# A change to a kernel

A Trainium2 kernel in raw Bass. Each change is traced through the code before it is run; then its result is given, and at the end why.

## The inputs

The reference program's inputs, by name, type and shape:

~~~text
x: float32 [32, 128, 128]
ctx_1024: float32 [32, 128, 128]
L0_attn_ddlerp_w: float32 [128, 128]
L0_attn_mix_r: float32 [128]
L0_attn_mix_k: float32 [128]
L0_attn_mix_v: float32 [128]
L0_attn_mix_g: float32 [128]
L0_attn_mix_w: float32 [128]
L0_attn_r_w: float32 [128, 128]
L0_attn_k_w: float32 [128, 128]
L0_attn_v_w: float32 [128, 128]
L0_attn_g_w: float32 [128, 128]
L0_attn_w_w: float32 [128, 128]
L0_attn_out_w: float32 [128, 128]
L0_attn_gn_weight: float32 [128]
L0_attn_gn_bias: float32 [128]
L0_xattn_wq_w: float32 [128, 1024]
L0_xattn_wq_b: float32 [1024]
L0_xattn_wk_w: float32 [128, 1024]
L0_xattn_wk_b: float32 [1024]
L0_xattn_wv_w: float32 [128, 1024]
L0_xattn_wv_b: float32 [1024]
L0_xattn_mk: float32 [1, 128, 1024]
L0_xattn_mv: float32 [1, 128, 1024]
L0_xattn_wo_w: float32 [1024, 128]
L0_xattn_wo_b: float32 [128]
L0_ffn_router_w: float32 [8, 128]
L0_ffn_w1: float32 [8, 512, 128]
L0_ffn_b1: float32 [8, 512]
L0_ffn_w2: float32 [8, 128, 512]
L0_ffn_b2: float32 [8, 128]
L1_attn_mask: int32 [2, 256]
L1_attn_Wq: float32 [128, 128]
L1_attn_Wk: float32 [128, 128]
L1_attn_Wv: float32 [128, 128]
L1_attn_gq: float32 [8]
L1_attn_bq: float32 [8]
L1_attn_gk: float32 [8]
L1_attn_bk: float32 [8]
L1_attn_Wo: float32 [128, 128]
L1_attn_bo: float32 [128]
L1_xattn_W_proj: float32 [128, 128]
L1_xattn_b_proj: float32 [128]
L1_ffn_weight: float32 [128, 128]
L1_ffn_bias: float32 [128]
L1_ffn_delta_w: float32 [128, 4]
L1_ffn_delta_act: float32 [1]
~~~

## The kernel

This version passes the check below. Parts that the changes do not touch are left out, as marked.

~~~python
from contextlib import ExitStack
import concourse.bass as bass
from concourse import mybir
F32 = mybir.dt.float32
BF16 = mybir.dt.bfloat16
U32 = mybir.dt.uint32
I32 = mybir.dt.int32
ALU = mybir.AluOpType
ACT = mybir.ActivationFunctionType
AX = mybir.AxisListType
D = 128
T = 128
SEQS = 32
GS = 4
GROUPS = SEQS // GS
N = GS * T
H = 16
DH = D // H
DK = 64
MEM = 128
KEYS = T + MEM
E = 8
F = 512
# ... lines 24 to 36 left out
KEPT_SEMS = ("ld_a", "ld_b", "ld_m")
SEMS = (
    "su_set", "su_dve", "su_act", "su_pe",
    "in_x", "in_ctx", "in_ctxT", "in_ctP", "st_r", "st_v", "rep_r0", "rep_r1", "rep_v0", "rep_v1", "st_out",
    "ln_st", "ln_mv", "ln_ve", "ln_rs",
# ... lines 42 to 51 stand in the diff
)
def decoder(nc, d):
    ctx = ExitStack()
    with ctx:
        def sb(name, shape, dt=F32):
            return ctx.enter_context(nc.sbuf_tensor(name, shape, dt))
        S = {n: ctx.enter_context(nc.semaphore(n)) for n in SEMS}
# ... lines 59 to 63 left out
        P = ctx.enter_context(nc.psum_tensor("P", [128, 8, 512], F32))
        ident = sb("ident", [128, 128])
# ... lines 66 to 75 left out
        wq = sb("wq", [128, H * DK])
# ... lines 77 to 79 left out
        bqs = sb("bqs", [128, 8])
# ... lines 81 to 84 left out
        rw = sb("rw", [128, E])
# ... lines 86 to 88 left out
        b2 = sb("b2", [E, 128])
# ... lines 90 to 99 left out
        xin = sb("xin", [128, GS, 128])
# ... lines 101 to 104 left out
        xT = sb("xT", [128, N])
# ... lines 106 to 112 left out
        QT, KT, V = big1, big2, big3
        Vt = V[:, :, :].rearrange("p a n -> p (a n)").rearrange("p (b n) -> p b n", b=GS)
        hT = big1[:, :, :].rearrange("p (e c) n -> p e c n", e=2)
        R8, KV = big2, big3
# ... lines 117 to 131 left out
        lg = sb("lg", [128, GS, E])
        g_gt = sb("g_gt", [128, GS, E, E])
        g_eq = sb("g_eq", [128, GS, E, E])
        rank = sb("rank", [128, GS, E])
        lse = sb("lse", [128, GS])
        gate = sb("gate", [128, GS, E])
        gT = sb("gT", [E, N])
# ... lines 139 to 146 left out
        xnA = lerp[:, 0, :].rearrange("p (b n) -> p b n", b=GS)
        xTb = lerp[:, 2, :]
# ... lines 149 to 153 left out
        def link(eng, ins):
            dve_steps[0] += 1
            ins.then_inc(S["dve"], 1)
            eng.wait_ge(S["dve"], dve_steps[0])
        def quantise_parts(eng, dst, src, n, factor):
# ... lines 159 to 163 left out
            def scale():
# ... lines 165 to 174 left out
            def spacing():
# ... lines 176 to 181 left out
            def rounding():
                link(eng, nc.vector.scalar_tensor_tensor(out=v[2], in0=v[1], scalar=0.5 * ROUND, in1=v[0],
                                                         op0=ALU.mult, op1=ALU.add))
                link(eng, nc.vector.scalar_tensor_tensor(out=v[0], in0=v[1], scalar=-0.5 * ROUND, in1=v[2],
                                                         op0=ALU.mult, op1=ALU.add))
                return nc.vector.tensor_tensor(o, v[0], bcast(sc, 2, BLK), ALU.mult)
            return scale, spacing, rounding
        def quantise(eng, dst, src, n, factor):
            scale, spacing, rounding = quantise_parts(eng, dst, src, n, factor)
# ... lines 191 to 193 left out
        def ln_heads(dve, s, seqs, src):
            k = s % 2
            for b in seqs:
                nc.vector.bn_stats(st[:, k, b, :], src[:, b, :]).then_inc(S["ln_st"], 1)
            for b in seqs:
                dve.wait_ge(S["ln_st"], GS * s + b + 1)
                nc.vector.bn_aggr(mvs[:, k, b, :], st[:, k, b, :]).then_inc(S["ln_mv"], 1)
            for b in seqs:
                dve.wait_ge(S["ln_mv"], GS * s + b + 1)
                nc.vector.tensor_scalar(ve[:, k, b:b + 1], mvs[:, k, b, 1:2], LN_EPS, None, ALU.add)\
                  .then_inc(S["ln_ve"], 1)
# ... lines 205 to 209 left out
        def ln_tails(dve, s, seqs, src, dst, done):
            k = s % 2
            for b in seqs:
                dve.wait_ge(S["ln_rs"], GS * s + b + 1)
                nc.vector.tensor_scalar(dst[:, b, :], src[:, b, :], mvs[:, k, b, 0:1], rstd[:, k, b:b + 1],
                                        ALU.subtract, ALU.mult).then_inc(S[done], 1)
        ALL = range(GS)
# ... lines 217 to 243 left out
        def xn_transposes(pe, stage, bank):
            pe.wait_ge(S[stage + "_xn"], GS)
            for b in range(GS):
                m = nc.tensor.transpose(P[:, bank, b * T:(b + 1) * T], xn[:, b, :], ident[:, :])
            m.then_inc(S[stage + "_xtp"], 1)
        def xn_channel(act, stage, bank, dst):
            act.wait_ge(S[stage + "_xtp"], 1)
            nc.scalar.copy(dst, P[:, bank, :]).then_inc(S[stage + "_xt"], 1)
# ... lines 252 to 255 left out
        def a_use(pe, u):
            pe.wait_ge(S["a_read"], u)
        def a_tensor_norm(pe):
            pe.wait_ge(S["a_xn"], GS)
            for b in range(GS):
                m = nc.tensor.transpose(a_bank(0)[:, b * T:(b + 1) * T], xnA[:, b, :], ident[:, :])
            m.then_inc(S["a_pe"], 1)
        def a_tensor_dd(pe):
            pe.wait_ge(S["a_read"], 1)
            nc.tensor.matmul(a_bank(1), wA[:, 0, :], XS[:, :, 0:T], start=True, stop=True).then_inc(S["a_pe"], 1)
        def a_tensor_mix(pe, i):
            a_use(pe, 2 + i)
            pe.wait_ge(S["a_lerp"], i + 1)
            nc.tensor.matmul(a_bank(2 + i), wA[:, 1 + i, :], lerp[:, i, :], start=True,
                             stop=True).then_inc(S["a_pe"], 1)
        def a_tensor_g(pe):
            a_use(pe, 6)
            pe.wait_ge(S["a_lerp"], 5)
            for b in range(GS):
                m = nc.tensor.matmul(a_bank(6)[:, b * T:(b + 1) * T], lerp[:, 4, b * T:(b + 1) * T],
                                     wA[:, 5, :], start=True, stop=True)
            m.then_inc(S["a_pe"], 1)
        def a_tensor_o(pe):
            a_use(pe, 7)
            pe.wait_ge(S["a_o"], 1)
# ... lines 281 to 283 left out
            m.then_inc(S["a_pe"], 1)
        def a_tensor_og(pe):
            a_use(pe, 8)
            pe.wait_ge(S["a_og"], 1)
            for b in range(GS):
                m = nc.tensor.transpose(a_bank(8)[:, b * T:(b + 1) * T], aw[:, 4, b * T:(b + 1) * T],
                                        ident[:, :])
            m.then_inc(S["a_pe"], 1)
        def a_tensor_out(pe):
            pe.wait_ge(S["a_read"], 9)
            for b in range(GS):
                m = nc.tensor.matmul(a_bank(9)[:, b * T:(b + 1) * T], aw[:, 5, b * T:(b + 1) * T],
                                     wA[:, 6, :], start=True, stop=True)
            m.then_inc(S["a_pe"], 1)
        def a_got(act, u):
            act.wait_ge(S["a_pe"], u + 1)
        def a_scalar_norm(act):
            a_got(act, 0)
            nc.scalar.copy(XS[:, :, 1:T + 1], b3(a_bank(0))).then_inc(S["a_read"], 1)
        def a_scalar_dd(act):
            a_got(act, 1)
            nc.scalar.activation(aw[:, 0, :], a_bank(1), ACT.Tanh).then_inc(S["a_read"], 1)
            act.wait_ge(S["a_read"], 2)
            nc.scalar.activation(aw[:, 1, :], aw[:, 0, :], ACT.Tanh, scale=0.5).then_inc(S["a_th"], 1)
        def a_scalar_r(act):
            a_got(act, 2)
            nc.scalar.copy(aw[:, 2, :], a_bank(2)).then_inc(S["a_read"], 1)
        def a_scalar_v(act):
            a_got(act, 3)
            nc.scalar.copy(aw[:, 6, :], a_bank(3)).then_inc(S["a_read"], 1)
        def a_scalar_k(act):
            a_got(act, 4)
            nc.scalar.copy(aw[:, 0, :], a_bank(4)).then_inc(S["a_read"], 1)
        def a_scalar_w(act):
            a_got(act, 5)
            nc.scalar.activation(aw[:, 1, :], a_bank(5), ACT.Tanh, scale=0.5).then_inc(S["a_read"], 1)
        def a_scalar_g(act):
            a_got(act, 6)
            nc.scalar.activation(aw[:, 4, :], a_bank(6), ACT.Tanh, scale=0.5).then_inc(S["a_g"], 1)
            nc.scalar.copy(aw[:, 5, :], a_bank(6)).then_inc(S["a_read"], 1)
        def a_scalar_o(act):
            a_got(act, 7)
            nc.scalar.copy(aw[:, 7, :], a_bank(7)).then_inc(S["a_read"], 1)
        def a_scalar_og(act):
            a_got(act, 8)
            nc.scalar.copy(aw[:, 5, :], a_bank(8)).then_inc(S["a_read"], 1)
        def a_sync(sp, beside_b):
            sp.wait_ge(S["a_read"], 3)
            sp.dma_start(d["scr_r"], aw[:, 2, :]).then_inc(S["st_r"], 16)
            sp.wait_ge(S["a_read"], 4)
# ... lines 334 to 336 left out
            for half in range(2):
                rows = slice(4 * half, 4 * half + 4)
                sp.wait_ge(S["st_v"], 16)
                sp.dma_start(KV[:, rows, :],
                             bcast(d["scr_v"].rearrange("(h j) n -> h j n", j=DH)[:, rows, :]
                                   .rearrange("h j n -> h (j n)"), 1, DH)).then_inc(S[f"rep_v{half}"], 16)
                sp.wait_ge(S["st_r"], 16)
# ... lines 344 to 364 stand in the diff
            link(dve, nc.vector.tensor_tensor(b3(aw[:, 3, :]), XS[:, :, 1:T + 1], XS[:, :, 0:T], ALU.subtract))
        def a_vector_base(dve):
            dve.wait_ge(S["a_th"], 1)
            link(dve, nc.vector.tensor_scalar(aw[:, 4, :], aw[:, 1, :], -0.5, 0.5, ALU.mult, ALU.add))
            link(dve, nc.vector.tensor_tensor(aw[:, 3, :], aw[:, 3, :], aw[:, 4, :], ALU.mult))
            link(dve, nc.vector.tensor_tensor(b3(aw[:, 4, :]), XS[:, :, 1:T + 1], b3(aw[:, 3, :]), ALU.subtract))
        def a_vector_mix(dve, lo, hi):
            for i in range(lo, hi):
                nc.vector.scalar_tensor_tensor(out=lerp[:, i, :], in0=aw[:, 3, :], scalar=mix[:, i:i + 1],
                                               in1=aw[:, 4, :], op0=ALU.mult, op1=ALU.add).then_inc(S["a_lerp"], 1)
        def a_vector_decay(dve):
            dve.wait_ge(S["a_read"], 6)
            link(dve, nc.vector.tensor_scalar(aw[:, 1, :], aw[:, 1, :], 0.5 * EXP_MHALF, 0.5 * EXP_MHALF,
                                              ALU.mult, ALU.add))
            nc.vector.memset(b3(aw[:, 1, :])[:, :, 0:1], 0.0).then_inc(S["a_dec"], 1)
            dve.wait_ge(S["a_dec"], 1)
        def a_vector_silu(dve):
            dve.wait_ge(S["a_read"], 7)
            link(dve, nc.vector.tensor_scalar(aw[:, 4, :], aw[:, 4, :], 0.5, 0.5, ALU.mult, ALU.add))
            link(dve, nc.vector.tensor_tensor(aw[:, 5, :], aw[:, 5, :], aw[:, 4, :], ALU.mult))
        def a_vector_scan(dve, j):
            dve.wait_ge(S["a_kv"], j + 1)
            nc.vector.tensor_tensor_scan(KV[:, j, :], aw[:, 1, :], KV[:, j, :], 0.0, ALU.mult,
                                         ALU.add).then_inc(S["a_scan"], 1)
        def a_vector_sr(dve, j):
            dve.wait_ge(S["a_scan"], j + 1)
# ... lines 391 to 398 stand in the diff
            else:
                link(dve, m)
        def a_vector_norm(dve):
            dve.wait_ge(S["a_read"], 8)
            o4 = aw[:, 7, :].rearrange("p (b g c) -> p b g c", b=GS, c=DH)
            w4 = aw[:, 2, :].rearrange("p (b g c) -> p b g c", b=GS, c=DH)
            dve.wait_ge(S["st_r"], 16)
            link(dve, head_norm(dve, o4, w4, o4, H, GN_EPS))
            link(dve, nc.vector.tensor_tensor(b3(aw[:, 7, :]), b3(aw[:, 7, :]), bcast(gnw[:, :], 1, GS), ALU.mult))
            link(dve, nc.vector.tensor_tensor(b3(aw[:, 7, :]), b3(aw[:, 7, :]), bcast(gnb[:, :], 1, GS), ALU.add))
            nc.vector.tensor_tensor(aw[:, 4, :], aw[:, 7, :], aw[:, 5, :], ALU.mult).then_inc(S["a_og"], 1)
        def a_vector_out(dve):
            dve.wait_ge(S["a_pe"], 10)
            nc.vector.tensor_tensor(xin[:, :, :], xin[:, :, :], b3(a_bank(9)), ALU.add).then_inc(S["a_x"], 1)
        B_UNITS = 4 * GS
        LAG_PT, LAG_PV = 2, 3
        def b_ring_order():
            order = []
            for i in range(B_UNITS + LAG_PV):
                if i >= LAG_PV:
                    u = i - LAG_PV
                    if u % 4 == 0 and u >= 4:
                        order.append(("wo", u // 4 - 1))
                    order.append(("pv", u))
# ... lines 423 to 459 stand in the diff
                b, half = c // 2, c % 2
                dve.wait_ge(S["b_vp"], 1 + c if c < 3 else c - 2 + before)
                nc.vector.tensor_tensor(Vt[:, b, half * 512:(half + 1) * 512], P[:, VB[c], :],
                                        bv[:, half * 512:(half + 1) * 512], ALU.add).then_inc(S["b_v"], 1)
# ... lines 464 to 470 stand in the diff
                else:
# ... lines 472 to 480 stand in the diff
                    pe.wait_ge(S["b_exp"], i - 1)
                for cc in range(2):
                    for hh in range(2):
                        bank = P[:, 2 * (i % 2) + hh, :]
                        rows = slice(64 * hh, 64 * hh + 64)
                        q = QT[rows, c0 + cc, b * T:(b + 1) * T]
                        nc.tensor.matmul(bank[:, cc * KEYS:cc * KEYS + T], q, KT[rows, c0 + cc, b * T:(b + 1) * T],
                                         start=True, stop=True)
                        m = nc.tensor.matmul(bank[:, cc * KEYS + T:(cc + 1) * KEYS], q, mkT[rows, c0 + cc, :],
                                             start=True, stop=True)
                m.then_inc(S["b_s"], 1)
            def transposes(i):
                pe.wait_ge(S["b_norm"], i + 1)
                if i == 0:
                    pe.wait_ge(S["b_v"], 3)
# ... lines 496 to 529 left out
            for i in range(B_UNITS + LAG_PV):
# ... lines 531 to 537 left out
                if i >= LAG_PV:
                    values(u)
                if i in beside:
                    beside[i]()
            project(GS - 1)
# ... lines 543 to 554 stand in the diff
                    if i >= 3:
                        act.wait_ge(S["b_pt"], i - 2)
                    for h in range(4):
                        e = nc.scalar.activation(pr[:, i % 3, h * KEYS:(h + 1) * KEYS],
                                                 P[:, 2 * (i % 2) + h // 2, (h % 2) * KEYS:(h % 2 + 1) * KEYS],
                                                 ACT.Exp, bias=nm[:, i % 3, h:h + 1],
                                                 accum_out=rs[:, i % 3, h:h + 1])
                    e.then_inc(S["b_exp"], 1)
                if i >= LAG_PT:
# ... lines 564 to 567 left out
                    nc.scalar.copy(ptS[:, u % 2, :], P[:, 4:6, :].rearrange("p a n -> p (a n)"))\
                      .then_inc(S["b_pts"], 1)
                if i in beside:
                    beside[i]()
        def b_vector(dve, s, prev, nxt):
# ... lines 573 to 600 stand in the diff
            def row_max(i):
                dve.wait_ge(S["b_s"], i + 1)
# ... lines 603 to 633 left out
            for i in range(B_UNITS + LAG_PV):
# ... lines 635 to 638 left out
                if c_pending:
                    ln_tails(dve, s["C"], [c_pending.pop()], x, xn, "c_xn")
                if i >= LAG_PV:
# ... lines 642 to 644 left out
                if i in beside:
                    beside[i]()
            read_ring(todo.pop(0))
# ... lines 648 to 660 stand in the diff
                    if n >= 4:
                        pe.wait_ge(S["c_h"], n - 3)
                    nc.tensor.matmul(P[:, n % 4, :], w1[:, n, :], xT[:, :], start=True, stop=True)\
                      .then_inc(S["c_w1"], 1)
            def down(e):
                pe.wait_ge(S["c_h"], FC * (e + 1))
                if e >= 2:
                    pe.wait_ge(S["c_acc"], e - 1)
                for b in range(GS):
                    bank = b if e == E - 1 else 4 + e % 2
                    for c in range(FC):
                        m = nc.tensor.matmul(P[:, bank, b * T:(b + 1) * T], hT[:, e % 2, c, b * T:(b + 1) * T],
# ... lines 673 to 709 stand in the diff
                    act.wait_ge(S["c_w1"], n + 1)
                    if e >= 2:
                        act.wait_ge(S["c_w2"], e - 1)
                    nc.scalar.activation(hT[:, e % 2, c, :], P[:, n % 4, :], ACT.Gelu,
                                         bias=b1[:, n:n + 1]).then_inc(S["c_h"], 1)
# ... lines 715 to 730 stand in the diff
            dve.wait_ge(S["c_lg"], 1)
            link(dve, nc.vector.tensor_copy(lg[:, :, :], P[:, 5, 0:GS * E].rearrange("p (b e) -> p b e", e=E)))
            other, own = bcast(lg[:, :, :], 2, E), bcast(lg[:, :, :], 3, E)
# ... lines 734 to 737 left out
            link(dve, nc.vector.tensor_reduce(gate[:, :, :], g_gt[:, :, :, :], AX.X, ALU.add))
            link(dve, nc.vector.tensor_scalar(gate[:, :, :], gate[:, :, :], 1.5, None, ALU.is_lt))
            link(dve, nc.vector.tensor_tensor(rank[:, :, :], gate[:, :, :], lg[:, :, :], ALU.mult))
            link(dve, nc.vector.tensor_reduce(lse[:, :], rank[:, :, :], AX.X, ALU.add))
            nc.vector.scalar_tensor_tensor(out=lg[:, :, :], in0=bcast(lse[:, :], 2, E), scalar=-0.5,
                                           in1=lg[:, :, :], op0=ALU.mult, op1=ALU.add).then_inc(S["c_thin"], 1)
# ... lines 744 to 754 stand in the diff
                    dve.wait_ge(S["c_acc"], e)
                for b in range(GS):
                    m = nc.vector.scalar_tensor_tensor(out=x[:, b, :], in0=P[:, 4 + e % 2, b * T:(b + 1) * T],
                                                       scalar=gate[:, b, e:e + 1], in1=x[:, b, :],
                                                       op0=ALU.mult, op1=ALU.add)
                m.then_inc(S["c_acc"], 1)
# ... lines 761 to 794 stand in the diff
                dve.wait_ge(S["a_x"], 1)
                layer_norm(dve, s["B"], xin, xn, "b_xn")
            add(6)
            dve.wait_ge(S["c_acc"], E - 1)
            for b in range(GS):
                dve.wait_ge(S["c_w2"], E + b)
                nc.vector.scalar_tensor_tensor(out=x[:, b, :], in0=P[:, b, b * T:(b + 1) * T],
                                               scalar=gate[:, b, E - 1:E], in1=x[:, b, :],
                                               op0=ALU.mult, op1=ALU.add).then_inc(S["c_acc"], 1)
                dve.wait_ge(S["c_acc"], E + b)
# ... lines 805 to 813 left out
        def h_tensor(pe, nxt):
            def scores(i):
                e, n, r = i // D_UNITS, i // 2, i % 2
                b = n % GS
                rows = slice(64 * r, 64 * r + 64)
# ... lines 819 to 864 left out
            for i in range(H_UNITS + LAG_PV):
                if i < H_UNITS:
                    scores(i)
                u = i - LAG_PV
                if u % 2 == 0 and u >= 2:
                    project(u // 2 - 1)
                if 0 <= i - LAG_PT < H_UNITS:
# ... lines 872 to 886 stand in the diff
                    u = i - LAG_PT
# ... lines 888 to 890 left out
                    nc.scalar.copy(ptS[:, u % 2, :], P[:, 4:6, :].rearrange("p a n -> p (a n)"))\
# ... lines 892 to 902 left out
        def h_vector(dve, s, nxt):
# ... lines 904 to 932 left out
            for i in range(H_UNITS + LAG_PV):
# ... lines 934 to 939 left out
                if 1 <= i <= H_UNITS:
# ... lines 941 to 951 stand in the diff
                    pool.wait_ge(S["h_s"], 2 * n - 2)
# ... lines 953 to 966 left out
            for b in range(GS):
                values(b)
                ln_pow(pool, s["E"], [b])
# ... lines 970 to 973 left out
                                        bcast(mask8[:, :], 2, T), ALU.mult)
# ... lines 975 to 1020 stand in the diff
            dve.wait_ge(S["d_sq"], 1)
            v3 = hn_v[:, :].rearrange("p (b g) -> p b g", b=GS)
            y3 = hn_y[:, :].rearrange("p (b g) -> p b g", b=GS)
            link(dve, nc.vector.tensor_reduce(v3, qkq.rearrange("p b (g c) -> p b g c", c=DH), AX.X, ALU.add))
            link(dve, nc.vector.tensor_scalar(hn_v[:, :], hn_v[:, :], 1.0 / DH, LN_EPS, ALU.mult, ALU.add))
            inv_sqrt(dve, hn_v[:, :], hn_y[:, :], hn_t[:, :])
            nc.vector.tensor_tensor(qkn.rearrange("p b (g c) -> p b g c", c=DH),
                                    P[:, 0:4, 0:256].rearrange("p b (g c) -> p b g c", c=DH),
                                    bcast(y3, 3, DH), ALU.mult).then_inc(S["d_qkn"], 1)
            v = P[:, 0:4, 256:384].rearrange("p b (a c) -> p b a c", a=4)
            for j in range(4):
                m = nc.vector.tensor_copy(vm[:, :, :, 40 * j:40 * j + 8], v[:, :, :, 8 * j:8 * j + 8])
# ... lines 1033 to 1044 stand in the diff
            nc.scalar.activation(xT[:, b * T:(b + 1) * T], P[:, 7, b * T:(b + 1) * T], ACT.Copy,
                                 scale=DH ** -0.5).then_inc(S["e_xt"], 1)
        def f_tensor_transposes(pe):
            pe.wait_ge(S["f_xq"], 1)
            for b in range(GS):
                m = nc.tensor.transpose(P[:, 7, b * T:(b + 1) * T], xf[:, b, :], ident[:, :])
            m.then_inc(S["f_tp"], 1)
        def f_tensor_product(pe):
            pe.wait_ge(S["f_t"], 1)
            for b in range(GS):
                m = nc.tensor.matmul(P[:, 7, b * T:(b + 1) * T], xfT[:, b * T:(b + 1) * T], wqT[:, :],
                                     start=True, stop=True)
            m.then_inc(S["f_mm"], 1)
        def f_scalar(act):
            act.wait_ge(S["f_tp"], 1)
            nc.scalar.copy(xfT, P[:, 7, :]).then_inc(S["f_t"], 1)
        def f_vector_norm(dve, s):
            ln_tails(dve, s["F"], ALL, y, xf, "f_xn")
            dve.wait_ge(S["f_xn"], GS)
            link(dve, nc.vector.tensor_tensor(y, y, bcast(bias4[:, 3, :], 1, GS), ALU.add))
        def f_vector_out(dve):
            dve.wait_ge(S["f_mm"], 1)
            nc.vector.tensor_tensor(y, y, P[:, 7, :].rearrange("p (b n) -> p b n", b=GS), ALU.add)\
              .then_inc(S["f_y"], 1)
        def f_store(sp, rows):
            sp.wait_ge(S["f_y"], 1)
            sp.dma_start(d["out"][rows].rearrange("b t c -> t b c"), y).then_inc(S["st_out"], 16)
# ... lines 1072 to 1085 left out
        loads_m = [
# ... lines 1087 to 1093 left out
        with nc.Block() as block:
            @block.sync
            def _(sp):
                sp.dma_start(xin[:, :, :], d["x"][0:GS].rearrange("b t c -> t b c")).then_inc(S["in_x"], 16)
# ... lines 1098 to 1100 left out
                sp.wait_ge(S["a_pe"], 7)
# ... lines 1102 to 1111 left out
            def _(pe):
# ... lines 1113 to 1115 left out
                for i in range(4):
                    a_tensor_mix(pe, i)
                a_tensor_g(pe)
                pe.wait_ge(S["su_dve"], 1)
                nc.tensor.transpose(P[:, 5, 0:128], xf[:, 0, :], ident[:, :]).then_inc(S["su_pe"], 1)
                a_tensor_o(pe)
                a_tensor_og(pe)
                a_tensor_out(pe)
                xn_transposes(pe, "b", 7)
                pe.wait_ge(S["ld_b"], 16 * len(loads_b))
# ... lines 1126 to 1133 stand in the diff
                act.wait_ge(S["ld_a"], 16 * len(loads_a))
                nc.scalar.mul(bqs[:, :], bqk[:, 0, :], DK ** -0.5)
                nc.scalar.activation(pol[:, :], dlt[:, :], ACT.Tanh, scale=4.0).then_inc(S["su_act"], 1)
                a_scalar_norm(act)
                a_scalar_dd(act)
                a_scalar_r(act)
                a_scalar_v(act)
                a_scalar_k(act)
                a_scalar_w(act)
                a_scalar_g(act)
                act.wait_ge(S["su_pe"], 1)
                nc.scalar.copy(wqT[:, :], P[:, 5, 0:128])
                a_scalar_o(act)
                a_scalar_og(act)
# ... lines 1148 to 1154 stand in the diff
                nc.vector.memset(mhalf[:, :], -0.5).then_inc(S["su_set"], 1)
                nc.vector.memset(vm[:, :, :, :], 0.0)
                dve.wait_ge(S["su_set"], 2)
                dve.wait_ge(S["in_x"], 16)
                layer_norm(dve, 0, xin, xnA, "a_xn")
                dve.wait_ge(S["ld_a"], 16 * len(loads_a))
                a_vector_diff(dve)
                a_vector_base(dve)
                a_vector_mix(dve, 0, 5)
# ... lines 1164 to 1170 left out
                link(dve, nc.vector.tensor_tensor(w3, w3, bcast(hn_m[:, 0:32], 2, DH), ALU.subtract))
# ... lines 1172 to 1177 left out
                    link(dve, nc.vector.tensor_scalar(sfac[:, :], sfac[:, :], 1.0, None, ALU.add))
                link(dve, nc.vector.tensor_scalar(sfac[:, :], sfac[:, :], 0.25, None, ALU.mult))
# ... lines 1180 to 1189 stand in the diff
                layer_norm(dve, 1, xin, xn, "b_xn")
                dve.wait_ge(S["ld_b"], 16 * len(loads_b))
                b_vector_values(dve, (3, 4, 5, 6, 7), 0)
        nc.all_engine_barrier(sems_to_clear=all_sems)
        def group(g, prev, nxt):
            dve_steps[0] = 0
            s = {n: k for k, n in enumerate(("F" if prev else "") + ("ACBDE" if nxt else "CDE"))}
            with nc.Block() as block:
                @block.sync
                def _(sp):
# ... lines 1200 to 1210 left out
                    if nxt:
                        a_sync(sp, True)
                        sp.wait_ge(S["a_pe"], 7)
# ... lines 1214 to 1253 left out
        with nc.Block() as block:
# ... lines 1255 to 1269 left out
            def _(dve):
                ln_heads(dve, 0, ALL, y)
                f_vector_norm(dve, {"F": 0})
                quantise(dve, xf, xf, GS, sfac[:, 4:5]).then_inc(S["f_xq"], 1)
# ... lines 1274 to 1318 left out
~~~

## The check

Each version is built for the chip and then run in the instruction-level simulator with its race detector on. The run must end, and the outputs must be finite and agree with the reference within bounds. A version can fail by a data race, a semaphore race, a deadlock, NaN or inf, wrong values, a read of memory that it has not written, or a refusal by the build. The simulator fills memory that was never written with NaN and refuses most reads of bytes that still belong to an earlier tile. The race detector takes semaphore waits and drains, with what follows from them, as order. Queue order serves between TensorE's matmuls and transposes, except in the row-tile case below; on another engine it does not order a compute instruction's write after an earlier compute instruction's read, whatever the distance. It also counts as data races, when nothing orders them, two engines on one PSUM bank and 32-partition quadrant, reads included; two matmuls from different row tiles of one tiling mode into one bank and quadrant; and two Pool instructions in which different Q7 cores both read or both write the same 16 partitions, the cores being counted from each operand's start partition. A wait on an engine's compute instruction covers its earlier compute instructions. Most reads of SBUF or PSUM bytes last written under another tensor's name are refused, padding included.

## Change 1, to the kernel above

~~~diff
--- before.py
+++ after.py
@@ -42,10 +42,10 @@
     "a_xn", "b_xn", "c_xn", "d_xn", "e_xn", "f_xn", "b_xtp", "c_xtp", "d_xtp", "e_xtp",
     "b_xt", "c_xt", "d_xt", "e_xt",
     "dve",
-    "a_pe", "a_read", "a_th", "a_g", "a_lerp", "a_dec", "a_kv", "a_scan", "a_sr", "a_o", "a_og", "a_x",
+    "a_pe", "a_read", "a_th", "a_g", "a_lerp", "a_dec", "a_kv", "a_scan", "a_o", "a_og", "a_x",
     "b_qp", "b_kp", "b_vp", "b_k", "b_v", "b_q", "b_x",
     "b_s", "b_max", "b_exp", "b_norm", "b_pt", "b_pts", "b_pv", "b_ring", "b_wo",
-    "c_lg", "c_th", "c_thin", "c_gate", "c_gtp", "c_gt", "c_b2", "c_b2x", "c_w1", "c_h", "c_w2", "c_acc",
+    "c_lg", "c_th", "c_thin", "c_gate", "c_gtp", "c_gt", "c_b2", "c_w1", "c_h", "c_w2", "c_acc",
     "d_qkv", "d_sq", "d_qkn", "d_qkp", "d_q", "d_k", "d_vm", "e_vm",
     "h_km0", "h_km", "h_s", "h_max", "h_exp", "h_norm", "h_pt", "h_pts", "h_pv", "h_ring", "h_wo",
     "f_xq", "f_tp", "f_t", "f_mm", "f_y",
@@ -344,21 +344,12 @@
                 sp.dma_start(R8[:, rows, :],
                              bcast(d["scr_r"].rearrange("(h j) n -> h j n", j=DH)[:, rows, :]
                                    .rearrange("h j n -> h (j n)"), 1, DH)).then_inc(S[f"rep_r{half}"], 16)
-        SR_POOL = 3
         def a_gpsimd(pool):
             def kv(j):
                 pool.wait_ge(S[f"rep_v{j // 4}"], 16)
                 nc.gpsimd.tensor_tensor(KV[:, j, :], KV[:, j, :], aw[:, 0, :], ALU.mult).then_inc(S["a_kv"], 1)
-            def sr(j):
-                pool.wait_ge(S["a_scan"], j + 1)
-                pool.wait_ge(S[f"rep_r{j // 4}"], 16)
-                nc.gpsimd.tensor_tensor(KV[:, j, :], KV[:, j, :], R8[:, j, :], ALU.mult).then_inc(S["a_sr"], 1)
             pool.wait_ge(S["a_read"], 5)
-            for j in range(4):
-                kv(j)
-            for j in range(4, DH):
-                if j - 4 < SR_POOL:
-                    sr(j - 4)
+            for j in range(DH):
                 kv(j)
         def a_vector_diff(dve):
             dve.wait_ge(S["a_read"], 1)
@@ -391,8 +382,6 @@
             dve.wait_ge(S[f"rep_r{j // 4}"], 16)
             link(dve, nc.vector.tensor_tensor(KV[:, j, :], KV[:, j, :], R8[:, j, :], ALU.mult))
         def a_vector_add(dve, j):
-            if j < SR_POOL:
-                dve.wait_ge(S["a_sr"], j + 1)
             m = nc.vector.tensor_tensor(aw[:, 3, :], KV[:, 0, :] if j == 1 else aw[:, 3, :], KV[:, j, :], ALU.add)
             if j == DH - 1:
                 m.then_inc(S["a_o"], 1)
@@ -423,37 +412,43 @@
             order.append(("wo", GS - 1))
             return {key: n for n, key in enumerate(order)}, order
         b_ring, b_order = b_ring_order()
+        def q_bank(c):
+            return c if c < 4 else 6 + c % 2
         def b_tensor_queries(pe, lo, hi, beside_c):
             for c in range(lo, hi):
-                if c >= 4:
-                    pe.wait_ge(S["b_q"], c - 3)
-                elif beside_c:
+                if c >= 6:
+                    pe.wait_ge(S["b_q"], c - 1)
+                elif c < 4 and beside_c:
                     pe.wait_ge(S["c_acc"], E + c)
-                nc.tensor.matmul(P[:, c % 4, :], wq[:, c * 128:(c + 1) * 128], xTb, start=True, stop=True)\
+                nc.tensor.matmul(P[:, q_bank(c), :], wq[:, c * 128:(c + 1) * 128], xTb, start=True, stop=True)\
                   .then_inc(S["b_qp"], 1)
-        def b_tensor_keys(pe):
-            for c in range(8):
+        def b_tensor_keys(pe, lo, hi):
+            for c in range(lo, hi):
                 if c >= 2:
                     pe.wait_ge(S["b_k"], c - 1)
+                else:
+                    pe.wait_ge(S["b_q"], c + 7)
                 nc.tensor.matmul(P[:, 6 + c % 2, :], wk[:, c * 128:(c + 1) * 128], ctP, start=True, stop=True)\
                   .then_inc(S["b_kp"], 1)
-        VB = {0: 4, 1: 5, 2: 7, 3: 0, 4: 1, 5: 2, 6: 3, 7: 0}
+        VB = {0: 4, 1: 5, 2: 7, 3: 7, 4: 7, 5: 0, 6: 1, 7: 2}
         def b_tensor_values(pe, chunks, before=3):
             for c in chunks:
-                if c == 7:
+                if c == 3:
+                    pe.wait_ge(S["b_k"], 8)
+                elif c == 4:
                     pe.wait_ge(S["b_v"], before + 1)
                 nc.tensor.matmul(P[:, VB[c], :], ctP[:, (c // 2) * T:(c // 2 + 1) * T],
                                  wv[:, (c % 2) * 512:(c % 2 + 1) * 512], start=True, stop=True)\
                   .then_inc(S["b_vp"], 1)
-        def b_scalar_keys(act):
-            for c in range(8):
+        def b_scalar_keys(act, lo, hi):
+            for c in range(lo, hi):
                 act.wait_ge(S["b_kp"], c + 1)
                 nc.scalar.activation(KT[:, c, :], P[:, 6 + c % 2, :], ACT.Identity, bias=bqk[:, 1, c:c + 1])\
                   .then_inc(S["b_k"], 1)
         def b_scalar_queries(act, lo, hi):
             for c in range(lo, hi):
                 act.wait_ge(S["b_qp"], 1 + c)
-                nc.scalar.activation(QT[:, c, :], P[:, c % 4, :], ACT.Identity, bias=bqs[:, c:c + 1],
+                nc.scalar.activation(QT[:, c, :], P[:, q_bank(c), :], ACT.Identity, bias=bqs[:, c:c + 1],
                                      scale=DK ** -0.5).then_inc(S["b_q"], 1)
         def b_vector_values(dve, chunks, before=3):
             for c in chunks:
@@ -464,7 +459,7 @@
         def b_tensor(pe, prev, nxt):
             beside = {0: lambda: b_tensor_values(pe, (0,)), 1: lambda: b_tensor_values(pe, (1, 2))}
             if prev:
-                beside.update({5: lambda: f_tensor_transposes(pe), 6: lambda: f_tensor_product(pe)})
+                beside.update({6: lambda: f_tensor_transposes(pe), 7: lambda: f_tensor_product(pe)})
             def a_start():
                 if prev:
                     pe.wait_ge(S["f_y"], 1)
@@ -472,9 +467,9 @@
                     pe.wait_ge(S["b_v"], 3)
                 a_tensor_norm(pe)
             if nxt:
-                beside.update({8: a_start, 9: lambda: a_tensor_dd(pe), 11: lambda: a_tensor_mix(pe, 0),
-                               12: lambda: a_tensor_mix(pe, 1), 13: lambda: a_tensor_mix(pe, 2),
-                               14: lambda: a_tensor_mix(pe, 3), 15: lambda: a_tensor_g(pe)})
+                beside.update({9: a_start, 10: lambda: a_tensor_dd(pe), 13: lambda: a_tensor_mix(pe, 0),
+                               14: lambda: a_tensor_mix(pe, 1), 15: lambda: a_tensor_mix(pe, 2),
+                               16: lambda: a_tensor_mix(pe, 3), 17: lambda: a_tensor_g(pe)})
             def scores(i):
                 b, c0 = i // 4, 2 * (i % 4)
                 if i >= 2:
@@ -543,12 +538,12 @@
         def b_scalar(act, prev, nxt):
             beside = {}
             if prev:
-                beside.update({5: lambda: f_scalar(act)})
-            if nxt:
-                beside.update({8: lambda: a_scalar_norm(act), 9: lambda: a_scalar_dd(act),
-                               11: lambda: a_scalar_r(act), 12: lambda: a_scalar_v(act),
-                               13: lambda: a_scalar_k(act), 14: lambda: a_scalar_w(act),
-                               15: lambda: a_scalar_g(act)})
+                beside.update({6: lambda: f_scalar(act)})
+            if nxt:
+                beside.update({9: lambda: a_scalar_norm(act), 10: lambda: a_scalar_dd(act),
+                               13: lambda: a_scalar_r(act), 14: lambda: a_scalar_v(act),
+                               15: lambda: a_scalar_k(act), 16: lambda: a_scalar_w(act),
+                               17: lambda: a_scalar_g(act)})
             for i in range(B_UNITS + LAG_PT):
                 if i < B_UNITS:
                     act.wait_ge(S["b_max"], i + 1)
@@ -573,28 +568,21 @@
             def a_first():
                 dve.wait_ge(S["in_x"], 16)
                 ln_heads(dve, s["A"], ALL, xin)
-            def a_lerps():
-                a_vector_base(dve)
-                a_vector_mix(dve, 0, 2)
             beside = {}
             scale, spacing, rounding = quantise_parts(dve, xf, xf, GS, sfac[:, 4:5])
             if prev:
-                beside.update({2: scale, 3: spacing, 4: lambda: rounding().then_inc(S["f_xq"], 1),
-                               7: lambda: f_vector_out(dve)})
-            if nxt:
-                beside.update({5: a_first, 6: lambda: ln_tails(dve, s["A"], ALL, xin, xnA, "a_xn"),
-                               9: lambda: a_vector_diff(dve), 10: a_lerps,
-                               11: lambda: a_vector_mix(dve, 2, 4), 12: lambda: a_vector_mix(dve, 4, 5),
-                               16: lambda: a_vector_decay(dve), 17: lambda: a_vector_silu(dve)})
-            def first_beside():
-                b_vector_values(dve, (0,))
-                if prev:
-                    ln_heads(dve, s["F"], ALL, y)
+                beside.update({2: lambda: f_vector_norm(dve, s), 3: scale, 4: spacing,
+                               5: lambda: rounding().then_inc(S["f_xq"], 1), 8: lambda: f_vector_out(dve)})
+            if nxt:
+                beside.update({6: a_first, 7: lambda: ln_tails(dve, s["A"], ALL, xin, xnA, "a_xn"),
+                               10: lambda: a_vector_diff(dve), 11: lambda: a_vector_base(dve),
+                               12: lambda: a_vector_mix(dve, 0, 2), 13: lambda: a_vector_mix(dve, 2, 4),
+                               14: lambda: a_vector_mix(dve, 4, 5), 18: lambda: a_vector_decay(dve)})
             def second_beside():
                 b_vector_values(dve, (1, 2))
                 if prev:
-                    f_vector_norm(dve, s)
-            beside.update({0: first_beside, 1: second_beside})
+                    ln_heads(dve, s["F"], ALL, y)
+            beside.update({0: lambda: b_vector_values(dve, (0,)), 1: second_beside})
             nc.vector.tensor_tensor(x[:, :, :], xin[:, :, :], bcast(bias4[:, 0, :], 1, GS), ALU.add)\
               .then_inc(S["b_x"], 1)
             dve.wait_ge(S["b_x"], 1)
@@ -648,13 +636,11 @@
             assert not todo
             ln_tails(dve, s["C"], [c_pending.pop()], x, xn, "c_xn")
         def c_tensor(pe, nxt):
-            xn_transposes(pe, "c", 4)
-            pe.wait_ge(S["c_xt"], 1)
-            for b in range(GS):
-                m = nc.tensor.matmul(P[:, 5, b * E:(b + 1) * E], xT[:, b * T:(b + 1) * T], rw[:, :],
-                                     start=True, stop=True)
-            m.then_inc(S["c_lg"], 1)
-            pe.wait_ge(S["ld_m"], 16 * len(loads_m))
+            def router():
+                for b in range(GS):
+                    m = nc.tensor.matmul(P[:, 5, b * E:(b + 1) * E], xT[:, b * T:(b + 1) * T], rw[:, :],
+                                         start=True, stop=True)
+                m.then_inc(S["c_lg"], 1)
             def up(e):
                 for c in range(FC):
                     n = e * FC + c
@@ -673,37 +659,38 @@
                                              w2[:, e * FC + c, :], start=(c == 0), stop=(c == FC - 1))
                     if e == E - 1 or b == GS - 1:
                         m.then_inc(S["c_w2"], 1)
+            xn_transposes(pe, "c", 4)
+            pe.wait_ge(S["ld_m"], 16 * len(loads_m))
+            pe.wait_ge(S["c_xt"], 1)
             up(0)
+            router()
             up(1)
+            down(0)
+            up(2)
             pe.wait_ge(S["c_gate"], 1)
             for b in range(GS):
-                m = nc.tensor.transpose(P[0:E, 4, b * T:(b + 1) * T], gate[:, b, :], ident[:, :])
+                m = nc.tensor.transpose(P[0:E, 6, b * T:(b + 1) * T], gate[:, b, :], ident[:, :])
             m.then_inc(S["c_gtp"], 1)
+            down(1)
             pe.wait_ge(S["c_gt"], 1)
             for b in range(GS):
-                m = nc.tensor.matmul(P[:, 5, b * T:(b + 1) * T], gT[:, b * T:(b + 1) * T], b2[:, :],
+                m = nc.tensor.matmul(P[:, 6, b * T:(b + 1) * T], gT[:, b * T:(b + 1) * T], b2[:, :],
                                      start=True, stop=True)
             m.then_inc(S["c_b2"], 1)
-            down(0)
-            up(2)
-            pe.wait_ge(S["c_b2x"], 1)
-            down(1)
             for e in range(3, E):
                 up(e)
-                if nxt and e == E - 1:
-                    a_tensor_out(pe)
+                if nxt and e == 6:
+                    a_tensor_og(pe)
                 down(e - 1)
-                if nxt and e == 5:
+                if nxt and e == 4:
                     a_tensor_o(pe)
                 if nxt and e == 6:
-                    a_tensor_og(pe)
+                    a_tensor_out(pe)
             if nxt:
                 xn_transposes(pe, "b", 7)
             down(E - 1)
         def c_scalar(act, prev, nxt):
             xn_channel(act, "c", 4, xT[:, :])
-            act.wait_ge(S["c_thin"], 1)
-            nc.scalar.activation(rank[:, :, :], lg[:, :, :], ACT.Tanh).then_inc(S["c_th"], 1)
             def hidden(e):
                 for c in range(FC):
                     n = e * FC + c
@@ -715,16 +702,19 @@
             act.wait_ge(S["ld_m"], 16 * len(loads_m))
             hidden(0)
             hidden(1)
+            act.wait_ge(S["c_thin"], 1)
+            nc.scalar.activation(rank[:, :, :], lg[:, :, :], ACT.Tanh).then_inc(S["c_th"], 1)
+            hidden(2)
             act.wait_ge(S["c_gtp"], 1)
-            nc.scalar.copy(gT[:, :], P[0:E, 4, :]).then_inc(S["c_gt"], 1)
-            for e in range(2, E):
-                if nxt and e == 6:
+            nc.scalar.copy(gT[:, :], P[0:E, 6, :]).then_inc(S["c_gt"], 1)
+            for e in range(3, E):
+                if nxt and e == 5:
                     if prev:
                         act.wait_ge(S["st_out"], 16)
                     a_scalar_o(act)
-                if nxt and e == 7:
+                hidden(e)
+                if nxt and e == 6:
                     a_scalar_og(act)
-                hidden(e)
             if nxt:
                 xn_channel(act, "b", 7, xTb)
         def c_vector(dve, s, nxt):
@@ -744,11 +734,8 @@
             dve.wait_ge(S["c_th"], 1)
             link(dve, nc.vector.tensor_scalar(rank[:, :, :], rank[:, :, :], 0.5, 0.5, ALU.mult, ALU.add))
             nc.vector.tensor_tensor(gate[:, :, :], gate[:, :, :], rank[:, :, :], ALU.mult).then_inc(S["c_gate"], 1)
-            dve.wait_ge(S["c_b2"], 1)
+            dve.wait_ge(S["c_gate"], 1)
             dve.wait_ge(S["c_xn"], GS)
-            nc.vector.tensor_tensor(x[:, :, :], x[:, :, :], P[:, 5, :].rearrange("p (b n) -> p b n", b=GS), ALU.add)\
-              .then_inc(S["c_b2x"], 1)
-            dve.wait_ge(S["c_b2x"], 1)
             def add(e):
                 dve.wait_ge(S["c_w2"], e + 1)
                 if e >= 1:
@@ -761,34 +748,33 @@
             def scans(*rows):
                 for j in rows:
                     a_vector_scan(dve, j)
-            if nxt:
-                scans(0)
+            def outputs(*rows):
+                for j in rows:
+                    a_vector_sr(dve, j)
+                    if j >= 1:
+                        a_vector_add(dve, j)
+            if nxt:
+                a_vector_silu(dve)
+                scans(0, 1, 2)
             add(0)
             if nxt:
-                scans(1, 2)
+                scans(3)
+                outputs(0, 1, 2)
+            dve.wait_ge(S["c_b2"], 1)
+            link(dve, nc.vector.tensor_tensor(x[:, :, :], x[:, :, :], P[:, 6, :].rearrange("p (b n) -> p b n", b=GS),
+                                              ALU.add))
             add(1)
             if nxt:
-                scans(3, 4)
-                a_vector_sr(dve, 3)
-                a_vector_add(dve, 1)
+                scans(4, 5, 6)
+                outputs(3, 4)
             add(2)
             if nxt:
-                a_vector_sr(dve, 4)
-                scans(5, 6)
-                a_vector_add(dve, 2)
-                a_vector_add(dve, 3)
-                a_vector_add(dve, 4)
-                a_vector_sr(dve, 5)
-                a_vector_add(dve, 5)
+                scans(7)
+                outputs(5, 6, 7)
             add(3)
             if nxt:
-                scans(7)
-                for j in (6, 7):
-                    a_vector_sr(dve, j)
-                    a_vector_add(dve, j)
+                a_vector_norm(dve)
             add(4)
-            if nxt:
-                a_vector_norm(dve)
             add(5)
             if nxt:
                 a_vector_out(dve)
@@ -872,15 +858,17 @@
                     transposes(i - LAG_PT)
                 if i >= LAG_PV:
                     values(u)
-                e_tensor(pe, i)
+                e_tensor(pe, i, nxt)
+                if nxt and i < 2:
+                    b_tensor_values(pe, (3 + i,))
+                if i == LAG_PV - 1 and nxt:
+                    pe.wait_ge(S["b_k"], 8)
                 if nxt and i == H_UNITS + 1:
                     pe.wait_ge(S["h_exp"], H_UNITS)
-                    b_tensor_values(pe, (3, 4))
-            if nxt:
-                b_tensor_values(pe, (5,))
+                    b_tensor_values(pe, (5, 6))
+            if nxt:
+                b_tensor_values(pe, (7,))
             project(2 * GS - 1)
-            if nxt:
-                b_tensor_values(pe, (6, 7))
         def h_scalar(act):
             for i in range(H_UNITS + LAG_PT):
                 if i >= LAG_PT:
@@ -941,11 +929,13 @@
                     normalise(i - 1)
                 if i >= LAG_PV and i % 2 == 0:
                     read_outputs(i // 2 - 2)
+                if nxt and i < 2:
+                    b_vector_values(dve, (3 + i,))
                 if nxt and i == H_UNITS + 2:
-                    b_vector_values(dve, (3, 4))
+                    b_vector_values(dve, (5, 6))
             read_projected(2 * GS - 1)
             if nxt:
-                b_vector_values(dve, (5, 6, 7))
+                b_vector_values(dve, (7,))
         def h_gpsimd(pool, s):
             def keys(n):
                 if n >= 2:
@@ -975,46 +965,50 @@
         def d_tensor(pe, nxt):
             if nxt:
                 pe.wait_ge(S["b_xt"], 1)
-                b_tensor_queries(pe, 0, 5, True)
+                b_tensor_queries(pe, 0, 4, True)
             xn_transposes(pe, "d", 4)
             if nxt:
-                b_tensor_queries(pe, 5, 8, True)
-                pe.wait_ge(S["b_q"], 8)
+                b_tensor_queries(pe, 4, 6, True)
+                pe.wait_ge(S["b_q"], 4)
             pe.wait_ge(S["d_xt"], 1)
             for b in range(GS):
                 m = nc.tensor.matmul(P[:, b, 0:384], xT[:, b * T:(b + 1) * T], wD[:, :], start=True, stop=True)
             m.then_inc(S["d_qkv"], 1)
             if nxt:
                 pe.wait_ge(S["in_ctP"], 16)
-                b_tensor_keys(pe)
+                b_tensor_queries(pe, 6, 8, True)
+                b_tensor_keys(pe, 0, 5)
             pe.wait_ge(S["d_qkn"], 1)
             for k in (1, 0):
                 for b in range(GS):
                     m = nc.tensor.transpose(P[:, 4 + k, b * T:(b + 1) * T], qkn[:, b, k * 128:(k + 1) * 128],
                                             ident[:, :])
                 m.then_inc(S["d_qkp"], 1)
+            if nxt:
+                b_tensor_keys(pe, 5, 8)
             pe.wait_ge(S["d_q"], 1)
             pe.wait_ge(S["d_vm"], 1)
-            if nxt:
-                pe.wait_ge(S["b_k"], 8)
         def d_scalar(act, prev, nxt):
             if nxt:
-                b_scalar_queries(act, 0, 5)
+                b_scalar_queries(act, 0, 4)
             xn_channel(act, "d", 4, xT[:, :])
             if nxt:
-                b_scalar_queries(act, 5, 8)
+                b_scalar_queries(act, 4, 6)
             if prev:
                 act.wait_ge(S["st_out"], 16)
             act.wait_ge(S["d_qkv"], 1)
             nc.scalar.activation(qkq[:, :, :], P[:, 0:4, 0:256], ACT.Square).then_inc(S["d_sq"], 1)
             if nxt:
-                b_scalar_keys(act)
+                b_scalar_queries(act, 6, 8)
+                b_scalar_keys(act, 0, 5)
             act.wait_ge(S["d_qkp"], 1)
             nc.scalar.activation(kTd, P[:, 5, :], ACT.Identity, bias=gbqk[:, 3:4], scale=gbqk[:, 2:3])\
               .then_inc(S["d_k"], 1)
             act.wait_ge(S["d_qkp"], 2)
             nc.scalar.activation(qT, P[:, 4, :], ACT.Identity, bias=gbqk[:, 1:2], scale=gbqk[:, 0:1])\
               .then_inc(S["d_q"], 1)
+            if nxt:
+                b_scalar_keys(act, 5, 8)
         def d_vector(dve):
             dve.wait_ge(S["d_xn"], GS)
             link(dve, nc.vector.tensor_tensor(x[:, :, :], x[:, :, :], bcast(bias4[:, 1, :], 1, GS), ALU.add))
@@ -1033,12 +1027,14 @@
             m.then_inc(S["d_vm"], 1)
             dve.wait_ge(S["d_k"], 1)
             spread_keys(nc.vector, kTd, 0).then_inc(S["h_km0"], 1)
-        def e_tensor(pe, i):
+        def e_tensor(pe, i, nxt):
             if 6 <= i < 6 + 2 * GS and i % 2 == 0:
                 b = i // 2 - 3
                 pe.wait_ge(S["e_xn"], b + 1)
                 if b:
                     pe.wait_ge(S["e_xt"], b)
+                elif nxt:
+                    pe.wait_ge(S["b_v"], 5)
                 nc.tensor.transpose(P[:, 7, b * T:(b + 1) * T], xn[:, b, :], ident[:, :]).then_inc(S["e_xtp"], 1)
         def e_scalar(act, b):
             act.wait_ge(S["e_xtp"], b + 1)
@@ -1126,8 +1122,7 @@
                 pe.wait_ge(S["b_xt"], 1)
                 b_tensor_queries(pe, 0, 8, False)
                 pe.wait_ge(S["in_ctP"], 16)
-                b_tensor_keys(pe)
-                pe.wait_ge(S["b_q"], 8)
+                b_tensor_keys(pe, 0, 8)
                 b_tensor_values(pe, (3, 4, 5, 6, 7), 0)
             @block.scalar
             def _(act):
@@ -1148,7 +1143,7 @@
                 xn_channel(act, "b", 7, xTb)
                 act.wait_ge(S["ld_b"], 16 * len(loads_b))
                 b_scalar_queries(act, 0, 8)
-                b_scalar_keys(act)
+                b_scalar_keys(act, 0, 8)
             @block.vector
             def _(dve):
                 nc.vector.memset(XS[:, :, :], 0.0).then_inc(S["su_set"], 1)
@@ -1180,10 +1175,9 @@
                 quantise(dve, xf[:, 0:1, :], wf[:, :].unsqueeze(1), 1, sfac[:, 0:4]).then_inc(S["su_dve"], 1)
                 for j in range(DH):
                     a_vector_scan(dve, j)
-                for j in range(1, DH):
-                    if j >= SR_POOL:
-                        a_vector_sr(dve, j)
-                    a_vector_add(dve, j)
+                    a_vector_sr(dve, j)
+                    if j >= 1:
+                        a_vector_add(dve, j)
                 a_vector_norm(dve)
                 a_vector_out(dve)
                 dve.wait_ge(S["a_x"], 1)
~~~

### Trace

1. Hunks in order.
 - Semaphores: `a_sr` and `c_b2x` go.
 - Pool loses its three `sr` products; VectorE takes all eight, on KV and R8.
 - Queries use banks 0-3, then 6/7 through `q_bank`. Keys are split by `lo, hi`. `VB` gives chunks 3 and 4 bank 7, and chunks 5, 6, 7 banks 0, 1, 2.
 - B: the F and A pieces move one or two iterations later on PE, ScalarE and VectorE; silu moves to C.
 - C tensor: up(0), router, up(1), down(0), up(2), gate transposes to bank 6, down(1), b2 product to bank 6; then the A pieces at e = 4 and 6.
 - C scalar: router tanh after `hidden(1)`, `a_scalar_o` before `hidden(5)`, `a_scalar_og` after `hidden(6)`.
 - C vector: the b2 addition to x moves from before `add(0)` to after it; scans and outputs are regrouped.
 - H, D, E: chunks 3 and 4 go to i = 0 and 1, keys are split 0-4 and 5-7, and `e_tensor` waits `b_v`. The setup block follows.

2. Does any wait on a removed semaphore survive? `a_vector_add` drops its `a_sr` wait, and each product is now linked: `link(dve, ... KV[:, j, :], R8[:, j, :], ALU.mult)`. j = 0 waits `a_scan` 1 and `rep_r0` 16; j = 4 waits 5 and `rep_r1`; j = 7 waits 8. The addition at j = 1 reads rows 0 and 1, both linked. This closes, in setup too.

3. Queries. c = 0..3 wait `c_acc` 8..11, and the total is 7 + 4 = 11. c = 4 goes to bank 6 with no wait of its own, but PE has waited for `c_acc` 11, which covers VectorE's earlier read of bank 6. c = 5 goes to bank 7, whose reader was covered by `b_xt`. The wD products into banks 0-3 wait `b_q` 4. c = 6 waits 5 and c = 7 waits 6. Keys c = 0 and 1 wait `b_q` 7 and 8, and c = 2 waits `b_k` 1. Each bank's last reader is covered.

4. Can D lock? ScalarE does queries 0-3, the channel, queries 4-5, Square, queries 6-7, keys 0-4, k, q, keys 5-7. PE does key c = 7 after `b_k` 6, which ScalarE reaches after q; q needs only `d_qkp` 2, issued before. No cycle. Aliases of `xTb` beyond `lerp[:, 2, :]` are in left-out lines.

5. Values. Chunk 3 waits `b_k` 8, so key 7 has left bank 7. Chunk 4 waits `b_v` 4 (1 in setup), which is chunk 3's read. VectorE waits `b_vp` 4, 5, 6, 7, 8 for chunks 3..7, against 3 + 5 increments. Chunks 5 and 6 follow `h_exp` H_UNITS. E's first transpose into bank 7 waits `b_v` 5. In setup, banks 0-2 are covered by `b_q` 8 inside the keys. Closed.

6. B shifts. VectorE i = 5 raises `f_xq`; PE i = 6 transposes; ScalarE i = 6 copies; PE i = 7 multiplies; VectorE i = 8 raises `f_y`; PE i = 9 waits it. Then ScalarE i = 9 gives `a_read` 1, PE i = 10 does dd, ScalarE i = 10 `a_th`, VectorE i = 11 the base, and PE i = 13 the first mix. PE i = 17 does g, inside range(19); ScalarE i = 17 is the last of range(18); decay at i = 18 needs `a_read` 6, from ScalarE i = 16. No cycle.

7. C with nxt. `a_o` comes after `add(2)`, which needs `c_w2` 3, from down(2) at e = 3. PE waits `a_o` at e = 4 after down(3). ScalarE reads it before `hidden(5)`, and `a_vector_norm` follows `add(3)`. At e = 6, PE has issued up(6) before og, so `hidden(6)` and then `a_scalar_og` proceed. down(5) needs `c_acc` 4, already raised by `add(3)`. `a_tensor_out` waits `a_read` 9. down(6) needs `c_acc` 5, from `add(4)`. No lock.

8. Bank 6 in C: the gate transposes wait `c_gate`, ScalarE reads after `c_gtp`, the b2 product waits `c_gt`, and VectorE reads after `c_b2`. Operands [E, N] and [E, 128] are unchanged. Closed.

9. x in C. The removed block had `.then_inc(S["c_b2x"], 1)` and `dve.wait_ge(S["c_b2x"], 1)` between the b2 addition and `add(0)`. Now `add(0)` writes all four x[:, b, :] and ends with `m.then_inc(S["c_acc"], 1)`. Its only later VectorE wait is `if e >= 1: dve.wait_ge(S["c_acc"], e)`, inside `add(1)`. Between them stands `link(dve, nc.vector.tensor_tensor(x[:, :, :], x[:, :, :], P[:, 6, :]...` . Does anything wait for `add(0)` before this reads x?

10. With nxt true, `outputs(0, 1, 2)` comes between. Its products and additions are linked, so a wait on a later VectorE instruction covers `add(0)`. Closed for those groups.

11. With nxt false, both `if nxt:` bodies vanish; the dictionary's `"CDE"` arm, `c_tensor(pe, nxt)` and the closing F block show such a group. VectorE then runs `add(0)`, `dve.wait_ge(S["c_b2"], 1)`, the x addition. Does `c_b2` imply `c_acc` 1? PE raises it after up(2), the gate transposes, down(1) and `c_gt`. `down(e)` waits `c_acc` only for e >= 2. up(2) waits `c_h`, `hidden(2)` waits `c_w2` 1, `c_gate` was raised before `add(0)`. None depends on `add(0)`. The read and rewrite of x are unordered with its writes. The Trainium skill's VectorE page says the per-op DRAIN does not make a same-engine read-after-write safe.

12. Weighing. Step 11 is missing on every schedule of the group without a successor; every group before it closes on the printed lines. No earlier deadlock, unwritten read or illegal operand appeared. The forecast is a reported data race on `x` between `add(0)` and the b2 addition.

Verdict before the run: it fails with a data race (chance of passing: 5 in 100).

### Result

The version failed with a data race.

~~~text
RaceCondition: Single-core race (core 0)
READ(x) without proper synchronization with prior op WRITE(x) which is DVE instruction #3275, but this READ is only synchronized with DVE instructions through #3274.
Prior Instruction I-8173 : DVE TensorScalarPtr wait:S[c_w2]>=1 out=[dt.float32@x_set:[[512, 128], [1, 128]]] in=[dt.float32@P_set+2048:[[4096, 128], [1, 128]], dt.float32@gate_set:[[32, 128], [1, 1]], dt.float32@x_set:[[512, 128], [1, 128]]] op0=AluOpType.mult reverse0=False op1=AluOpType.add reverse1=False apply_transpose=False is_tensor_scalar_addr=False is_scalar_tensor_tensor=True is_tensor_tensor_scan=False negate_second_output=False 
Current Instruction I-8178 : DVE TensorTensor wait:S[c_b2]>=1 out=[dt.float32@x_set:[[512, 128], [1, 512]]] in=[dt.float32@x_set:[[512, 128], [1, 512]], dt.float32@P_set+3072:[[4096, 128], [1, 512]]] op=AluOpType.add  update:S[dve]++1
~~~

## Trying a fix

Step 11 of the trace found this. I-8173, waiting for `c_w2` 1, is the first `x` write of `add(0)`; I-8178, waiting only for `c_b2` 1, is the b2 addition. DVE #3275 thus lies beyond the #3274 already covered. It needs `c_acc` 1 before I-8178.

~~~diff
--- before.py
+++ after.py
@@ -761,4 +761,5 @@
                 scans(3)
                 outputs(0, 1, 2)
+            dve.wait_ge(S["c_acc"], 1)
             dve.wait_ge(S["c_b2"], 1)
             link(dve, nc.vector.tensor_tensor(x[:, :, :], x[:, :, :], P[:, 6, :].rearrange("p (b n) -> p b n", b=GS),
~~~

The last instruction of `add(0)` raises `c_acc` to 1, so the wait covers all four writes of `x` before the addition reads and rewrites it. The existing link then orders `add(1)`. The increment depends on nothing after the wait, so no deadlock arises, and no count changes. With a successor the wait is already satisfied by the linked outputs. The remaining risk is a fault in the later phases of the last group, which this one may have hidden. Chance of passing: 90 in 100.

The patched version passed the check.

The pass confirms that a wait for `c_acc` 1 before the b2 addition closes the race in the simulator and brings no deadlock there; the patched version was not run on a chip. The patch cures the fault and keeps the whole change. It gives up only the overlap of `add(0)` with the b2 addition in the group without a successor.

## Why change 1 failed

The rule comes from the check: on VectorE, queue order does not order one instruction's read and rewrite of `x` after an earlier instruction's write of it; a wait or an explicit drain must. Before the change the b2 addition preceded `add(0)`, and the wait on `c_b2x` stood between them.

The Trainium skill's VectorE page agrees that the DRAIN is no fence for a same-engine read-after-write. Its stale cases are a scalar operand and the tail of the tile just written, and one intervening op removes them. Here the last write's tail is read at the end of a 512-element stream. Harm on a chip is unclear and not run.

The trace in hindsight. The trace's forecast was right. Step 11 decided it, from the waits set out in step 9; both hold. Step 11 infers the group with `nxt` false from the printed arms, because its call is left out. The message supports the inference: ids I-8173 to I-8178 leave room for four others, whereas `scans(3)` and `outputs(0, 1, 2)` alone would add six VectorE instructions to the three remaining writes. Step 4 left the aliases of `xTb` open. The patched version's pass settles that doubt for the simulator, along with the bank and deadlock questions of steps 3 to 8.

To carry over. When an in-place update is moved behind another update of the same buffer on VectorE, check each value of the build-time flags: with the optional work between them gone, a wait or an explicit drain must still cover the earlier update's last write.
